# A change to a kernel

A Trainium2 kernel in raw Bass. Each change is traced through the code before it is run; then its result is given, and at the end why.

## The inputs

From the reference program:

~~~python
kernel_name = 'mk_pixart_seq_d2_seqx_r8_73e909'
~~~

The reference program's inputs, by name, type and shape:

~~~text
x: float32 [2, 512, 128]
ctx_1024: float32 [2, 77, 128]
cond_1024: float32 [2, 128]
L0_xcond_ln1_g: float32 [128]
L0_xcond_ln1_b: float32 [128]
L0_xcond_aff1_w: float32 [128, 256]
L0_xcond_aff1_b: float32 [256]
L0_xcond_ln2_g: float32 [128]
L0_xcond_ln2_b: float32 [128]
L0_xcond_aff2_w: float32 [128, 256]
L0_xcond_aff2_b: float32 [256]
L0_xcond_sa_qw: float32 [128, 128]
L0_xcond_sa_qb: float32 [128]
L0_xcond_sa_kw: float32 [128, 128]
L0_xcond_sa_kb: float32 [128]
L0_xcond_sa_vw: float32 [128, 128]
L0_xcond_sa_vb: float32 [128]
L0_xcond_sa_ow: float32 [128, 128]
L0_xcond_sa_ob: float32 [128]
L0_xcond_ca_qw: float32 [128, 128]
L0_xcond_ca_qb: float32 [128]
L0_xcond_ca_kw: float32 [128, 128]
L0_xcond_ca_kb: float32 [128]
L0_xcond_ca_vw: float32 [128, 128]
L0_xcond_ca_vb: float32 [128]
L0_xcond_ca_ow: float32 [128, 128]
L0_xcond_ca_ob: float32 [128]
L0_xcond_ffn_w1: float32 [128, 512]
L0_xcond_ffn_b1: float32 [512]
L0_xcond_ffn_w2: float32 [512, 128]
L0_xcond_ffn_b2: float32 [128]
L1_xcond_ln_gamma: float32 [128]
L1_xcond_ln_beta: float32 [128]
L1_xcond_Wq: float32 [128, 128]
L1_xcond_Wk: float32 [128, 128]
L1_xcond_Wv: float32 [128, 128]
L1_xcond_router_W: float32 [384, 3]
L1_xcond_router_b: float32 [3]
L1_xcond_e_w1: float32 [3, 384, 256]
L1_xcond_e_b1: float32 [3, 256]
L1_xcond_e_w2: float32 [3, 256, 128]
L1_xcond_e_b2: float32 [3, 128]
L1_xcond_gate_w1: float32 [384, 128]
L1_xcond_gate_b1: float32 [128]
L1_xcond_gate_w2: float32 [128, 128]
L1_xcond_gate_b2: float32 [128]
L1_xcond_out_w: float32 [128, 128]
L1_xcond_out_b: float32 [128]
~~~

## The kernel

This version passes the check below. Parts that the changes do not touch are left out, as marked.

~~~python
from contextlib import ExitStack
import concourse.bass as bass
from concourse import mybir
F32 = mybir.dt.float32
BF16 = mybir.dt.bfloat16
ALU = mybir.AluOpType
ACT = mybir.ActivationFunctionType
AX = mybir.AxisListType
B, L, D = 2, 512, 128
H, DH = 16, 8
LC = 77
DFF = 512
P = 128
QT = L // P
E, RH = 3, 256
RC = RH // P
NE = E * RC + 1
NF = DFF // P
EPS = 1e-5
SCALE = 1.0 / (DH ** 0.5)
SCALE1 = D ** -0.5
HEADS = 4
GROUPS = H // HEADS
PARTS = 3
Q_RUNS = [(0, 3), (1, 2), (2, 1)]
K_RUNS = [(None, 3), (None, 2), (None, 1)]
STACK_DMAS = 16 * 3
STRIP_DMAS = 16 * 2
DIRECT_DMAS = 16 * 6
STACK = 6 * DH
STRIP = 64
VECTORS = [("ln1_g", 1), ("ln1_b", 1), ("aff1_b", 2), ("ln2_g", 1), ("ln2_b", 1), ("aff2_b", 2),
           ("sa_qb", 1), ("sa_kb", 1), ("sa_vb", 1), ("sa_ob", 1), ("ca_qb", 1), ("ca_kb", 1),
           ("ca_vb", 1), ("ca_ob", 1), ("ffn_b1", DFF // P), ("ffn_b2", 1), ("ln_gamma", 1),
           ("ln_beta", 1), ("e_b1", E * RC), ("gate_b1", 1), ("gate_b2", 1), ("out_b", 1),
           ("cond", B)]
EARLY = [("vec", sum(n for _, n in VECTORS)), ("aff1_w", 2 * D), ("sa_qw", D), ("sa_kw", D),
         ("sa_vw", D)]
LATE = [("ctxT", B * LC), ("ca_kw", D), ("ca_vw", D), ("Wk", D), ("WqT", D), ("Wv", D),
        ("sa_ow", D), ("ca_qw", D), ("ca_ow", D), ("aff2_w", 2 * D), ("ffn_w1", DFF),
        ("ffn_w2", DFF), ("router_W", 3 * E), ("e_w1", 3 * E * RH), ("e_w2", E * RC * D),
        ("gate_w1", 3 * D), ("gate_w2", D), ("out_w", D)]
def places(fields):
    at, out = 0, {}
    for name, n in fields:
        out[name] = at
        at += n
    return out, at
VEC_AT, _ = places(VECTORS)
EARLY_AT, EARLY_N = places(EARLY)
LATE_AT, LATE_N = places(LATE)
SELF, CROSS = 0, 1
TWO_ONES = 1 + 0x3F80 / 2 ** 23
EVENTS = (4 * QT, 4)
WARM = 8
ROUND = ("M", 0, 1, "M", "V", "M", 2, "M", 3)
WITH_V = ROUND.index("V")
END = len(ROUND) - 1
HIDDEN_RING = (3, 6)
RING = 2 * GROUPS
def plan():
    steps = []
    pairs = [[(kind, b, g) for g in range(2 * r, 2 * r + 2)]
             for kind, b, r in ((SELF, 0, 0), (SELF, 0, 1), (SELF, 1, 0), (CROSS, 0, 0), (CROSS, 0, 1),
                                (SELF, 1, 1), (CROSS, 1, 0), (CROSS, 1, 1))]
    units = [unit for pair in pairs for unit in pair]
    rounds = [(u, kt) for u in units for kt in range(QT if u[0] == SELF else 1)]
    first_round = {u: n for n, (u, kt) in enumerate(rounds) if kt == 0}
    reached = {u for u in units if u[0] == SELF}
    todo = {u: list(range(EVENTS[u[0]])) for u in units}
    due = {}
    def maxima(n=1):
        for _ in range(n):
            ready = sorted((u for u in reached if todo[u]), key=lambda u: (u[0] == SELF, units.index(u)))
            if ready:
                u = ready[0]
                steps.append(("maxima", u, todo[u].pop(0)))
                if not todo[u]:
                    steps.append(("split",) + u)
    def put(n, place, *what):
        due.setdefault((n, place), []).extend(what)
    maxima(EVENTS[SELF])
    steps.append(("mrows",) + units[0])
    for _ in range(WARM):
        maxima()
        steps.append(("warm", 2))
    for n, (unit, kt) in enumerate(rounds):
        kind, b, g = unit
        if unit == (CROSS, 1, 0):
            due.clear()
            steps += [("values",) + rounds[n - 1] + (n - 1,), ("gather", SELF, 1, 1)]
            steps += [("ffn1", 0, 0), ("natural", SELF, 1, 1), ("normalise", SELF, 1, 1), ("ffn1", 0, 1)]
            steps += [("turn", SELF, 1), ("ffn1", 0, 2), ("project", SELF, 1), ("residual", SELF, 1)]
            steps += [("ffn1", 0, 3), ("queries", 1), ("rests", 1), ("strips", 1)]
            steps += [("ffn2", 0, c) for c in range(NF)]
            steps += [("norm", 1, 0), ("norm_back", 1, 0), ("context", 0), ("hidden_x", 0, 0)]
            steps += [("context_probs", 0), ("hidden_x", 0, 1), ("context_value", 0)]
            steps += [("hidden_ev", 0, 0), ("router", 0), ("hidden_ev", 0, 1)]
            reached |= {u for u in units if u[:2] == (CROSS, 1)}
            for c in range(2, NE):
                steps += hidden(0, c, c + 1)
                if c == 2:
                    steps += [("router_probs", 0)]
                maxima(EVENTS[CROSS])
                if c >= 3:
                    steps += [("mrows", CROSS, 1, c - 3)]
        if kt == (QT if kind == SELF else 1) - 1 and g % 2 == 1:
            r = g // 2
            put(n + 1, WITH_V + 1, ("gather", kind, b, r))
            put(n + 1, END, ("natural", kind, b, r))
            put(n + 2, 0, ("normalise", kind, b, r))
            if r == 1:
                put(n + 2, WITH_V - 1, ("turn", kind, b))
                put(n + 2, END, ("project", kind, b))
                put(n + 3, 0, ("residual", kind, b))
                if kind == SELF:
                    put(n + 3, 3, ("queries", b))
                    put(n + 3, WITH_V + 1, ("rests", b))
                    put(n + 3, WITH_V + 2, ("strips", b))
                    put(n + 6, 4, ("reach", b))
                else:
                    put(n + 4, 0, ("norm", 0, b))
                    put(n + 5, END, ("norm_back", 0, b))
        ahead = rounds[n + 2][0] if n + 2 < len(rounds) else unit
        if n + 2 < len(rounds) and rounds[n + 2][1] == 0 and ahead[0] + ahead[1] < 2:
            put(n, END if ahead[0] == CROSS else WITH_V + 1, ("mrows",) + ahead)
        if CROSS in (kind, ahead[0]):
            put(n, 3, ("warm", 1))
            put(n, WITH_V + 1, ("warm", 1))
        for place, token in enumerate(ROUND):
            for step in due.pop((n, place), []):
                if step[0] == "reach":
                    reached |= {u for u in units if u[:2] == (CROSS, step[1])}
                else:
                    steps.append(step)
            if token == "M":
                maxima()
            elif token == "V" and n and unit != (CROSS, 1, 0):
                steps.append(("values",) + rounds[n - 1] + (n - 1,))
            elif token == "V":
                if n == 0:
                    steps.append(("warm", 4))
            else:
                steps.append(("scores", unit, kt, n, token))
                steps.append(("exps", unit, kt, n, token))
    steps += [("values",) + rounds[-1] + (len(rounds) - 1,), ("gather", CROSS, 1, 1), ("spread", 0)]
    steps += [("natural", CROSS, 1, 1), ("normalise", CROSS, 1, 1), ("combine", 0, 0)]
    steps += [("turn", CROSS, 1), ("combine", 0, 1), ("project", CROSS, 1), ("residual", CROSS, 1)]
    steps += [("combine", 0, 2), ("norm", 0, 1)]
    steps += [("combine", 0, c) for c in range(3, E * RC)] + [("norm_back", 0, 1), ("routed", 0)]
    steps += [("ffn1", 1, c) for c in range(NF)] + [("out", 0)]
    steps += [("ffn2", 1, c) for c in range(NF)] + [("norm", 1, 1), ("norm_back", 1, 1)]
    steps += [("context", 1)] + [("hidden_x", 1, c) for c in range(4)]
    steps += [("context_probs", 1), ("hidden_x", 1, 4), ("context_value", 1), ("hidden_x", 1, 5)]
    steps += [("hidden_ev", 1, 0), ("router", 1)] + [("hidden_ev", 1, c) for c in range(1, 4)]
    steps += [("router_probs", 1), ("hidden_ev", 1, 4), ("hidden_ev", 1, 5)] + hidden(1, 6, NE)
    steps += [("spread", 1)] + [("combine", 1, c) for c in range(E * RC)] + [("routed", 1), ("out", 1)]
    return steps
def hidden(b, first, end):
    return [(half, b, c) for c in range(first, end) for half in ("hidden_x", "hidden_ev")]
def counts(steps):
    seen, out = {}, []
    for s in steps:
        k = s[0]
        out.append(seen.get(k, 0))
        seen[k] = out[-1] + 1
    return out
def block_program(nc, x_nat, x_T, early, late, router_b, e_b2, out_T):
    steps = plan()
    nth = counts(steps)
    TURNS = {"mrows": "mT_out", "natural": "o_out", "turn": "oT_out", "project": "x_out",
             "queries": "rest_qx", "norm": "n_normed", "norm_back": "nT_out0"}
    bank_reader, before = [], None
    for st, n in zip(steps, nth):
        turn = st[0] in TURNS and (not st[0].startswith("norm") or st[1:] == (0, 0)) and st[0] != "normalise"
        bank_reader.append((turn, before))
        if turn:
            before = (TURNS[st[0]], n + 1)
    event_at, ev = {}, 0
    for s in steps:
        if s[0] == "maxima":
            event_at[s[1:]] = ev
            ev += 1
    norm_nth = {s[1:]: nth[i] for i, s in enumerate(steps) if s[0] == "norm"}
    fill_nth = {s[1:]: nth[i] for i, s in enumerate(steps) if s[0] == "gather"}
    turn_nth = {s[1:]: nth[i] for i, s in enumerate(steps) if s[0] == "turn"}
    normalise_nth = {s[1:]: nth[i] for i, s in enumerate(steps) if s[0] == "normalise"}
    residual_nth = {s[1:]: nth[i] for i, s in enumerate(steps) if s[0] == "residual"}
    ROUNDS = sum(s[0] == "scores" for s in steps) // HEADS
    CROSS_1 = ROUNDS - GROUPS
    split_nth = {s[1:]: nth[i] for i, s in enumerate(steps) if s[0] == "split"}
    mrows_nth = {s[1:]: nth[i] for i, s in enumerate(steps) if s[0] == "mrows"}
    queries_nth = {s[1]: nth[i] for i, s in enumerate(steps) if s[0] == "queries"}
    with ExitStack() as ctx:
        def sb(name, shape, dt=F32):
            return ctx.enter_context(nc.sbuf_tensor(name, shape, dt))
        def psum(name, shape, dt=F32):
            return ctx.enter_context(nc.psum_tensor(name, shape, dt))
        def sem(name):
            return ctx.enter_context(nc.semaphore(name))
        xn = sb("xn", [P, B * QT, D])
        xT = sb("xT", [P, B, L])
        w_early = sb("w_early", [P, EARLY_N])
        w_late = sb("w_late", [P, LATE_N])
        rb_row = sb("rb_row", [1, E])
        b2_rows = sb("b2_rows", [E, D])
        ident = sb("ident", [P, P])
        ident16 = sb("ident16", [P, P], BF16)
        ones_row = sb("ones_row", [1, P])
        pick = sb("pick", [E, E, P])
        half = sb("half", [P, B * QT])
        stats = sb("stats", [P, B * QT, 6])
        mv = sb("mv", [P, B * QT, 2])
        rstd = sb("rstd", [P, B * QT])
        aff = sb("aff", [P, 2, 2, B])
        lnA = sb("lnA", [P, 2, B])
        lnB = sb("lnB", [P, 2, B])
        normed = sb("normed", [P, B * QT, D])
        xnT = sb("xnT", [P, B, L])
        QS = sb("QS", [P, B, H // 2, L], BF16)
        KS = sb("KS", [P, B, H // 2, L], BF16)
        QX = sb("QX", [P, B, H // 2, L], BF16)
        KX = sb("KX", [P, H // 2, B * LC], BF16)
        part = sb("part", [P, 2, PARTS, L], BF16)
        rest = sb("rest", [P, 2, L])
        partx = sb("partx", [P, PARTS, B * LC], BF16)
        restx = sb("restx", [P, B * LC])
        VS = sb("VS", [P, B * QT, H, 32])
        VX = sb("VX", [LC, B, H, 32])
        PT = sb("PT", [P, 2, HEADS, L])
        negm = sb("negm", [P, RING, QT, 2, 2])
        mrest = sb("mrest", [P, RING, QT, 2, 2])
        mpart = sb("mpart", [P, RING, QT, 2, PARTS, 2], BF16)
        mT = sb("mT", [PARTS * HEADS, 2, L], BF16)
        U = sb("U", [P, 2, L])
        rden = sb("rden", [P, 2, QT, 8])
        O = sb("O", [P, B, QT, D])
        OT = sb("OT", [P, L])
        csa = sb("csa", [P, 2])
        kT1 = sb("kT1", [P, B * LC])
        kfold = sb("kfold", [P, B * LC])
        v1 = sb("v1", [LC, B, D])
        hbias = sb("hbias", [P, E * RC + 1, B])
        rbias = sb("rbias", [P, B, E])
        hT = VS[:, :, :, :].rearrange("p (b a) h c -> p b (a h c)", b=B).rearrange("p b (f t) -> p b f t", t=L)
        s1 = sb("s1", [P, B, QT, LC])
        mx1 = sb("mx1", [P, B, QT])
        sum1 = sb("sum1", [P, B, QT])
        rec1 = sb("rec1", [P, B, QT])
        p1T = sb("p1T", [LC, B, L])
        evT = sb("evT", [P, B, L])
        lg = sb("lg", [P, B, QT, E])
        rmx = sb("rmx", [P, B, QT])
        rsum = sb("rsum", [P, B, QT])
        rrec = sb("rrec", [P, B, QT])
        prT = sb("prT", [E, B, L])
        eh = sb("eh", [P, B, E * RC + 1, L])
        rtT = PT[:, 0, 0:2, :]
        gT = PT[:, 0, 2:4, :]
        dT = PT[:, 1, 0:2, :]
        S = psum("S", [P, 3, 512])
        ST = psum("ST", [P, 3, 512])
        UP = psum("UP", [P, 512])
        MB = psum("MB", [P, 512])
        MB16 = MB[:, :].bitcast(BF16)
        def bank(b, i):
            return [ST[:, 0, :], ST[:, 1, :], ST[:, 2, :], UP[:, :],
                    S[:, 0, :], S[:, 1, :], S[:, 2, :], MB[:, :]][4 * b + i]
        def norm_bank(site, b, i):
            return MB[:, :] if (site, b) == (0, 0) else bank(b, i)
        def hidden_bank(b, c):
            if b == 0:
                return bank(0, c % HIDDEN_RING[0])
            return [bank(0, 2), bank(0, 3), bank(0, 0), bank(0, 1), bank(1, 0), bank(1, 1)][c % HIDDEN_RING[1]]
        scr_q = nc.dram_tensor("scr_q", [B, 6, P, L], BF16, kind="Internal").ap()
        scr_k = nc.dram_tensor("scr_k", [B, 6, P, L], BF16, kind="Internal").ap()
        scr_kx = nc.dram_tensor("scr_kx", [6, P, B * LC], BF16, kind="Internal").ap()
        def ve(name, i=0, n=1):
            at = EARLY_AT["vec"] + VEC_AT[name] + i
            return w_early[:, at:at + n]
        def we(name, i=0, n=D):
            at = EARLY_AT[name] + i * D
            return w_early[:, at:at + n]
        def wl(name, i=0, n=D):
            at = LATE_AT[name] + i * D
            return w_late[:, at:at + n]
        names = """ld_x ld_early ld_xT ld_late ld_small consts ones_set zeros_set
            aff_ready aff_out stats_out rstd_in rstd_out bn_out normed_out normT_ready xnT_out0 xnT_out1
            q_ready k_ready v_ready q1_out k1_out v_out q2_out k2_out rest_q rest_k q3_out k3_out
            stack_q0 stack_q1 stack_k0 stack_k1 stack_kx strips_0 strips_1 strips_qx00 strips_qx01 strips_qx10 strips_qx11
            ctx_ready ctx_v_ready kx1_out kx_rest kx2_out kx3_out strips_kx vx_out kT1_out v1_out
            mod_step kfold_out small_ready small_out
            s_ready max_out negm_out mp1 mp2 mparts mrows_ready mT_out mrows_in0 mrows_in1
            st_ready exp_out u_ready u_out nat_ready rden_out o_out turn_ready oT_out
            proj_ready x_out qx_ready qx1_out rest_qx qx2_out qx3_out
            n_ready n_stats n_aggr n_var n_rstd n_normed nT_ready nT_out0 nT_out1
            f_ready f_out f2_ready x3_out l_s_ready l_max l_sub l_exp l_sum l_rec l_p l_pT l_pT_out
            l_ev l_ev_out r_ready r_lg r_mx r_sub r_exp r_sum r_rec r_p r_pT r_pT_out
            e_ready e_out pb_ready e_scaled e2_ready rt_out g2_ready g_out d_ready d_out y_out
            stored""".split()
        s = {n: sem(n) for n in names}
        block = ctx.enter_context(nc.Block())
        def query_strips(eng, b, q):
            row = STRIP * q
            for i, times in Q_RUNS:
                eng.wait_ge(s[f"qx{i + 1}_out"], b + 1)
                for _ in range(times):
                    eng.dma_start(QX[row:row + DH, b, :, :], part[64 * q:64 * q + 64, 0, i, :]
                                  ).then_inc(s[f"strips_qx{b}{q}"], 16)
                    row += DH
        @block.sync
        def _(sp):
            sp.dma_start(xn[:, :, :], x_nat).then_inc(s["ld_x"], 16)
            sp.dma_start(w_early[:, :], early).then_inc(s["ld_early"], 16)
            sp.dma_start(w_late[:, :], late).then_inc(s["ld_late"], 16)
            sp.dma_start(xT[:, :, :], x_T).then_inc(s["ld_xT"], 16)
            sp.dma_start(rb_row[:, :], router_b).then_inc(s["ld_small"], 16)
            sp.dma_start(b2_rows[:, :], e_b2).then_inc(s["ld_small"], 16)
            def stack(scr, dense, runs, done):
                at = 0
                for first, times in runs:
                    if first is None:
                        src = dense[:, 0:times, :]
                    else:
                        src = dense[:, first:first + 1, :].to_broadcast([P, times, dense.shape[2]])
                    sp.dma_start(scr[at:at + times].rearrange("i p t -> p i t"), src).then_inc(done, 16)
                    at += times
            def strips(dst, scr, done):
                for q in range(2):
                    sp.dma_start(dst[STRIP * q:STRIP * q + STACK].rearrange("p k t -> p (k t)"),
                                 scr[:, 64 * q:64 * q + 64, :].rearrange("i (d k) t -> i d (k t)", d=DH)
                                 ).then_inc(done, 16)
            for b in range(B):
# ... lines 334 to 339 left out
                sp.wait_ge(s[f"stack_q{b}"], STACK_DMAS)
                strips(QS[:, b, :, :], scr_q[b], s[f"strips_{b}"])
                sp.wait_ge(s[f"stack_k{b}"], STACK_DMAS)
                strips(KS[:, b, :, :], scr_k[b], s[f"strips_{b}"])
                if b == 0:
                    sp.wait_ge(s["kx3_out"], 1)
                    stack(scr_kx, partx[:, :, :], K_RUNS, s["stack_kx"])
            sp.wait_ge(s["stack_kx"], STACK_DMAS)
            strips(KX[:, :, :], scr_kx, s["strips_kx"])
            for i, step in enumerate(steps):
                if step[0] == "mrows":
                    k, b, g = step[1:]
                    n = nth[i]
                    sp.wait_ge(s["mT_out"], n + 1)
                    dst = QS if k == SELF else QX
                    for q in range(2):
                        row = STRIP * q + STACK
                        sp.dma_start(dst[row:row + PARTS, b, 2 * g:2 * g + 2, :],
                                     mT[2 * PARTS * q:2 * PARTS * (q + 1), n % 2, :]
                                     ).then_inc(s[f"mrows_in{n % 2}"], 16)
                elif step[0] == "strips":
                    b = step[1]
                    query_strips(sp, b, 0)
# ... lines 363 to 367 left out
        def _(pool):
# ... lines 369 to 391 left out
            for i, step in enumerate(steps):
                if step[0] == "split":
# ... lines 394 to 405 left out
                    g.tensor_tensor(mpart[:, sl, :, :, 2, :], mrest[:, sl, :, :, :], mpart[:, sl, :, :, 1, :], ALU.subtract).then_inc(s["mparts"], 1)
                elif step[0] == "strips":
                    query_strips(pool, step[1], 1)
                elif step[0] == "norm":
                    b = step[2]
                    pool.wait_ge(s["n_var"], nth[i] + 1)
# ... lines 412 to 414 left out
        def _(pe):
# ... lines 416 to 427 left out
            for b in range(B):
                pe.wait_ge(s[f"xnT_out{b}"], 1)
                mm(ST[:, 2 * b, :] if b else S[:, 0, :], we("sa_qw"), xnT[:, b, :], start=True, stop=True).then_inc(s["q_ready"], 1)
                mm(S[:, 1 + b, :], we("sa_kw"), xnT[:, b, :], start=True, stop=True).then_inc(s["k_ready"], 1)
                if b:
# ... lines 433 to 465 left out
            def maxima(unit, e):
                kind, b, g = unit
                n = event_at[unit, e]
                if n == 0:
                    pe.wait_ge(s["rest_q"], 1)
                    pe.wait_ge(s["rest_k"], 1)
                    pe.wait_ge(s["ones_set"], 8)
                if kind == SELF:
                    pe.wait_ge(s[f"strips_{b}"], 2 * STRIP_DMAS)
                else:
                    for q in range(2):
                        pe.wait_ge(s[f"strips_qx{b}{q}"], DIRECT_DMAS)
# ... lines 478 to 483 left out
                r = slice(STRIP * p, STRIP * p + STACK)
                if kind == SELF:
                    i, jj = e // 4, e // 2 % 2
                    last = mm(S[:, n % 3, :], QS[r, b, 2 * g + jj, i * P:(i + 1) * P],
                              KS[r, b, 2 * g + jj, :], start=True, stop=True)
                else:
                    for t in range(2):
                        for jj in range(2):
# ... lines 492 to 496 left out
            def scores(unit, kt, n, j):
# ... lines 498 to 510 left out
                block = 2 * g + j // 2
                if kind == SELF:
                    mm(ST[:, k % 3, :], KS[r, b, block, kt * P:(kt + 1) * P], QS[r, b, block, :],
                       start=True, stop=True).then_inc(s["st_ready"], 1)
                else:
                    mm(ST[0:LC, k % 3, :], KX[r, block, b * LC:(b + 1) * LC], QX[r, b, block, :],
                       start=True, stop=True).then_inc(s["st_ready"], 1)
            def values(unit, kt, n):
                kind, b, g = unit
                nk = QT if kind == SELF else 1
                first = g % 2 == 0 and kt == 0
                final = g % 2 == 1 and kt == nk - 1
                w = fill_nth[kind, b, g // 2]
                if first:
                    if w:
                        pe.wait_ge(s["u_out"], w)
                    else:
                        pe.wait_ge(s["v_out"], 2 * B)
                    if kind == CROSS:
                        pe.wait_ge(s["vx_out"], 2)
                        if b == 1:
                            pe.wait_ge(s["r_pT_out"], 1)
                pe.wait_ge(s["exp_out"], HEADS * (n + 1))
                for j in range(HEADS):
                    h = HEADS * g + j
                    if kind == SELF:
                        last = mm(UP[32 * j:32 * j + 32, :], VS[:, b * QT + kt, h, :], PT[:, n % 2, j, :],
                                  start=first, stop=final)
                    else:
                        last = mm(UP[32 * j:32 * j + 32, :], VX[:, b, h, :], PT[0:LC, n % 2, j, :],
                                  start=first, stop=final)
                last.then_inc(s["u_ready"], 1)
            for i, step in enumerate(steps):
                kind = step[0]
                turn, before = bank_reader[i]
                turn = turn or kind == "warm"
                if turn and before:
                    pe.wait_ge(s[before[0]], before[1])
                elif turn:
                    pe.wait_ge(s["kT1_out"], 1)
                    pe.wait_ge(s["kx_rest"], 1)
                if kind == "maxima":
                    maxima(*step[1:])
                elif kind == "warm":
                    for _ in range(step[1]):
                        mm(MB[:, :], KS[:, 0, 0, 0:P], KS[:, 0, 0, :], start=True, stop=True)
# ... lines 557 to 560 left out
                elif kind == "mrows":
# ... lines 562 to 566 left out
                    last.then_inc(s["mrows_ready"], 1)
                elif kind == "natural":
                    n = nth[i]
                    pe.wait_ge(s["u_out"], n + 1)
                    for t in range(QT):
                        last = nc.tensor.transpose(MB[:, t * P:(t + 1) * P], U[:, n % 2, t * P:(t + 1) * P], ident[:, :])
                    last.then_inc(s["nat_ready"], 1)
                elif kind == "turn":
                    pe.wait_ge(s["o_out"], normalise_nth[step[1:] + (1,)] + 1)
                    for t in range(QT):
                        last = nc.tensor.transpose(MB[:, t * P:(t + 1) * P], O[:, step[2], t, :], ident[:, :])
                    last.then_inc(s["turn_ready"], 1)
                elif kind == "project":
                    pe.wait_ge(s["oT_out"], nth[i] + 1)
                    mm(MB[:, :], wl("sa_ow" if step[1] == SELF else "ca_ow"), OT[:, :], start=True, stop=True).then_inc(s["proj_ready"], 1)
                elif kind == "queries":
                    b = step[1]
                    pe.wait_ge(s["x_out"], residual_nth[SELF, b] + 1)
                    mm(MB[:, :], wl("ca_qw"), xT[:, b, :], start=True, stop=True).then_inc(s["qx_ready"], 1)
                elif kind == "norm":
                    site, b = step[1:]
                    if site == 0:
                        pe.wait_ge(s["x_out"], residual_nth[CROSS, b] + 1)
                        if b == 1:
                            pe.wait_ge(s["max_out"], len(event_at))
                    else:
                        pe.wait_ge(s["x3_out"], b + 1)
                    for t in range(QT):
                        last = nc.tensor.transpose(norm_bank(site, b, 0)[:, t * P:(t + 1) * P], xT[:, b, t * P:(t + 1) * P], ident[:, :])
                    last.then_inc(s["n_ready"], 1)
                elif kind == "norm_back":
                    site, b = step[1:]
                    pe.wait_ge(s["n_normed"], norm_nth[site, b] + 1)
# ... lines 600 to 602 left out
                elif kind == "ffn1":
# ... lines 604 to 608 left out
                    elif b == 0 and c == 3:
                        pe.wait_ge(s["u_out"], fill_nth[SELF, 1, 1] + 1)
                    mm(bank(b, c), wl("ffn_w1", c), xnT[:, b, :], start=True, stop=True).then_inc(s["f_ready"], 1)
                elif kind == "ffn2":
                    b, c = step[1:]
                    pe.wait_ge(s["f_out"], NF * (b + 1) if c == 0 else NF * b + c + 1)
                    last = mm(bank(b, 3), wl("ffn_w2", c), hT[:, b, c, :], start=(c == 0), stop=(c == NF - 1))
                    if c == NF - 1:
# ... lines 617 to 682 left out
        def _(act):
            a = nc.scalar.activation
            def first_part(ps, bias, dense, out_sem):
                a(dense, ps, ACT.Identity, bias=bias).then_inc(out_sem, 1)
# ... lines 687 to 690 left out
            def values_out(b):
                act.wait_ge(s["v_ready"], b + 1)
                act.wait_ge(s["ones_set"], 8)
                dst = VS[:, b * QT:(b + 1) * QT, :, :].rearrange("p a (r s j) c -> p (a r) s j c", s=2, j=HEADS)
                src = UP[:, :].rearrange("p (ar s j d) -> p ar s j d", s=2, j=HEADS, d=DH)
                for sl in range(2):
                    nc.scalar.copy(dst[:, :, sl, :, 16 * sl:16 * sl + DH], src[:, :, sl, :, :]).then_inc(s["v_out"], 1)
# ... lines 698 to 716 left out
            for i, step in enumerate(steps):
                kind = step[0]
                if kind == "exps":
                    unit, kt, n, j = step[1:]
                    rows = P if unit[0] == SELF else LC
                    if n >= 2 and j == 0:
                        act.wait_ge(s["u_ready"], n - 1)
# ... lines 724 to 732 left out
                elif kind == "gather":
# ... lines 734 to 738 left out
                    nc.scalar.copy(U[:, n % 2, :], UP[:, :]).then_inc(s["u_out"], 1)
                elif kind == "turn":
                    act.wait_ge(s["turn_ready"], nth[i] + 1)
                    if nth[i]:
                        act.wait_ge(s["proj_ready"], nth[i])
                    nc.scalar.copy(OT[:, :], MB[:, :]).then_inc(s["oT_out"], 1)
                elif kind == "queries":
                    b = step[1]
                    act.wait_ge(s["qx_ready"], b + 1)
                    for name, count in [("strips_qx00", DIRECT_DMAS), ("strips_qx01", DIRECT_DMAS)] if b else [("stack_q1", STACK_DMAS)]:
                        act.wait_ge(s[name], count)
                    first_part(MB[:, :], ve("ca_qb"), part[:, 0, 0, :], s["qx1_out"])
                elif kind == "norm_back":
                    site, b = step[1:]
                    act.wait_ge(s["nT_ready"], norm_nth[site, b] + 1)
                    if site == 0:
                        scale, bias = lnA[:, 1, b:b + 1], lnB[:, 1, b:b + 1]
                    else:
                        scale, bias = ve("ln_gamma"), ve("ln_beta")
                    a(xnT[:, b, :], norm_bank(site, b, 1), ACT.Identity, bias=bias, scale=scale).then_inc(s[f"nT_out{b}"], 1)
# ... lines 759 to 787 left out
        def _(dve):
# ... lines 789 to 807 left out
            def later_parts(ps, bias, dense, rem, n, outs):
                first, r, second, third = [s[x] for x in outs]
                dve.wait_ge(first, n)
                v.scalar_tensor_tensor(rem, ps, bias, dense[:, 0, :], ALU.add, ALU.subtract).then_inc(r, 1)
                dve.wait_ge(r, n)
                v.tensor_copy(dense[:, 1, :], rem).then_inc(second, 1)
                dve.wait_ge(second, n)
                v.tensor_tensor(dense[:, 2, :], rem, dense[:, 1, :], ALU.subtract).then_inc(third, 1)
            Q_OUTS = ("q1_out", "rest_q", "q2_out", "q3_out")
            K_OUTS = ("k1_out", "rest_k", "k2_out", "k3_out")
# ... lines 818 to 837 left out
            for i, step in enumerate(steps):
                kind = step[0]
                if kind == "maxima":
# ... lines 841 to 846 left out
                    dve.wait_ge(s["s_ready"], n + 1)
                    if k == SELF:
                        v.tensor_reduce(negm[:, slot, e // 4, e % 2, e // 2 % 2:e // 2 % 2 + 1], S[:, n % 3, :], AX.X,
                                        ALU.max, negate=True).then_inc(s["max_out"], 1)
                    else:
                        c = 2 * (e // 2)
                        v.tensor_reduce(negm[:, slot, c:c + 2, e % 2, :],
                                        S[:, n % 3, 0:4 * LC].rearrange("p (t jj k) -> p t jj k", t=2, jj=2), AX.X,
                                        ALU.max, negate=True).then_inc(s["max_out"], 1)
                elif kind == "normalise":
                    n = nth[i]
                    k, b, r = step[1:]
# ... lines 859 to 861 left out
                    dve.wait_ge(s["rden_out"], n + 1)
                    if k == CROSS and r == 0:
                        dve.wait_ge(s["turn_ready"], turn_nth[SELF, b] + 1)
                    for sl in range(2):
                        o = O[:, b, :, :].rearrange("p t (r s j d) -> p t r s j d", r=2, s=2, j=HEADS)[:, :, r, sl, :, :]
# ... lines 867 to 869 left out
                    last.then_inc(s["o_out"], 1)
                elif kind == "residual":
                    k, b = step[1:]
                    n = nth[i]
# ... lines 874 to 876 left out
                    v.scalar_tensor_tensor(xT[:, b, :], MB[:, :], csa[:, k:k + 1], xT[:, b, :], ALU.add, ALU.add).then_inc(s["x_out"], 1)
                elif kind == "rests":
                    b = step[1]
                    later_parts(MB[:, :], ve("ca_qb"), part[:, 0, :, :], rest[:, 0, :], b + 1,
                                ("qx1_out", "rest_qx", "qx2_out", "qx3_out"))
                elif kind == "norm":
                    site, b = step[1:]
                    n = nth[i]
# ... lines 885 to 893 left out
                    v.tensor_scalar(rstd[:, b * QT:(b + 1) * QT], mv[:, b * QT:(b + 1) * QT, 1], EPS, None, ALU.add).then_inc(s["n_var"], 1)
                elif kind == "norm_back":
                    site, b = step[1:]
                    dve.wait_ge(s["n_rstd"], norm_nth[site, b] + 1)
# ... lines 898 to 958 left out
def e_w1(wl, c, part):
    if c == E * RC:
        return wl("gate_w1", part)
    return wl("e_w1", (part * E + c // RC) * RC + c % RC)
def router_w(w_late, part):
    at = LATE_AT["router_W"] + part * E
    return w_late[:, at:at + E]
def last_round(steps, gather):
    _, kind, b, r = gather
    return max(s[3] for s in steps if s[0] == "values" and s[1] == (kind, b, 2 * r + 1))
def modulation(dve, v, s, aff, lnA, lnB, ps, ve, site, bias, g, bb, out_sem):
    for i in range(2):
        last = v.tensor_scalar(aff[:, site, i, :], ps[:, B * i:B * i + B], ve(bias, i), None, ALU.add)
    last.then_inc(s["mod_step"], 1)
    dve.wait_ge(s["mod_step"], 2 * site + 1)
    v.tensor_scalar(lnA[:, site, :], aff[:, site, 0, :], ve(g), None, ALU.mult)
    v.tensor_scalar(lnB[:, site, :], aff[:, site, 0, :], ve(bb), None, ALU.mult).then_inc(s["mod_step"], 1)
    dve.wait_ge(s["mod_step"], 2 * site + 2)
    v.tensor_tensor(lnB[:, site, :], lnB[:, site, :], aff[:, site, 1, :], ALU.add).then_inc(out_sem, 1)
def kernel(**inputs):
# ... lines 979 to 989 left out
    def wide(w):
        n = w.shape[0] // P
        return w.reshape(n, P, -1).transpose(1, 0, 2).reshape(P, -1)
    vec = np.concatenate([(a["cond_1024"] if n == "cond" else a[n]).reshape(k, P).T for n, k in VECTORS], axis=1)
    late = dict(a, ctxT=a["ctx_1024"].reshape(B * LC, D).T, WqT=a["Wq"].T, ffn_w2=wide(a["ffn_w2"]),
                router_W=wide(a["router_W"]), gate_w1=wide(a["gate_w1"]),
                e_w1=a["e_w1"].reshape(E, 3, P, RH).transpose(2, 1, 0, 3).reshape(P, -1),
                e_w2=wide(a["e_w2"].reshape(E * RH, D)))
    feeds = {
        "x_nat": a["x"].reshape(B * QT, P, D).transpose(1, 0, 2),
        "x_T": a["x"].transpose(2, 0, 1),
        "early": np.concatenate([vec if n == "vec" else a[n] for n, _ in EARLY], axis=1),
        "late": np.concatenate([late[n] for n, _ in LATE], axis=1),
        "router_b": a["router_b"].reshape(1, E),
# ... lines 1004 to 1007 left out
    args = [nc.dram_tensor(k, v.shape, mybir.dt.from_np(v.dtype), kind="ExternalInput").ap() for k, v in feeds.items()]
    out = nc.dram_tensor("out_T", (B, D, L), F32, kind="ExternalOutput").ap()
# ... lines 1010 to 1013 left out
~~~

## The check

Each version is built for the chip and then run in the instruction-level simulator with its race detector on. The run must end, and the outputs must be finite and agree with the reference within bounds. A version can fail by a data race, a semaphore race, a deadlock, NaN or inf, wrong values, a read of memory that it has not written, or a refusal by the build. The simulator fills memory that was never written with NaN and refuses most reads of bytes that still belong to an earlier tile.

## Change 1, to the kernel above

~~~diff
--- before.py
+++ after.py
@@ -107,20 +107,25 @@
         if kt == (QT if kind == SELF else 1) - 1 and g % 2 == 1:
             r = g // 2
             put(n + 1, WITH_V + 1, ("gather", kind, b, r))
-            put(n + 1, END, ("natural", kind, b, r))
-            put(n + 2, 0, ("normalise", kind, b, r))
-            if r == 1:
+            if (kind, r) == (SELF, 1):
+                put(n + 1, END, ("natural", kind, b, r))
+                put(n + 2, 0, ("normalise", kind, b, r))
                 put(n + 2, WITH_V - 1, ("turn", kind, b))
                 put(n + 2, END, ("project", kind, b))
                 put(n + 3, 0, ("residual", kind, b))
-                if kind == SELF:
-                    put(n + 3, 3, ("queries", b))
-                    put(n + 3, WITH_V + 1, ("rests", b))
-                    put(n + 3, WITH_V + 2, ("strips", b))
-                    put(n + 6, 4, ("reach", b))
-                else:
-                    put(n + 4, 0, ("norm", 0, b))
-                    put(n + 5, END, ("norm_back", 0, b))
+                put(n + 3, 3, ("queries", b))
+                put(n + 3, WITH_V + 1, ("rests", b))
+                put(n + 3, WITH_V + 2, ("strips", b))
+                put(n + 6, 4, ("reach", b))
+            else:
+                put(n + 2, 3, ("natural", kind, b, r))
+                put(n + 2, WITH_V, ("normalise", kind, b, r))
+            if (kind, r) == (CROSS, 1):
+                put(n + 2, END, ("turn", kind, b))
+                put(n + 3, 3, ("project", kind, b))
+                put(n + 3, WITH_V, ("residual", kind, b))
+                put(n + 4, 0, ("norm", 0, b))
+                put(n + 5, END, ("norm_back", 0, b))
         ahead = rounds[n + 2][0] if n + 2 < len(rounds) else unit
         if n + 2 < len(rounds) and rounds[n + 2][1] == 0 and ahead[0] + ahead[1] < 2:
             put(n, END if ahead[0] == CROSS else WITH_V + 1, ("mrows",) + ahead)
~~~

### Trace

1. The diff has one hunk, inside `plan()`.
 - (SELF, r=1) keeps all its old places: `natural` at (n+1, END), `normalise` at (n+2, 0), `turn` at (n+2, 3), and so on up to `reach` at (n+6, 4).
 - Every other pair moves `natural` from (n+1, 8) to (n+2, 3), and `normalise` from (n+2, 0) to (n+2, 4).
 - (CROSS, 1) also moves `turn` to (n+2, 8), `project` to (n+3, 3) and `residual` to (n+3, 4). `norm` and `norm_back` keep their places.
 - Touched: the order of steps on PE, ACT and DVE, the PSUM bank `MB`, the buffers `U`, `rden`, `O`, `OT` and `xT`, and the semaphores `nat_ready`, `rden_out`, `o_out`, `turn_ready`, `oT_out`, `proj_ready` and `x_out`. No shape or operand changes.

2. Place semantics. `ROUND = ("M", 0, 1, "M", "V", "M", 2, "M", 3)` gives `WITH_V` = 4 and `END` = 8. The loop `for place, token in enumerate(ROUND)` appends the due steps of a place first and handles the token afterwards. Place 3 therefore emits its due list and then a `maxima`. Place 4 emits its due list and then `values`.

3. Round numbers. SELF units take 4 rounds and CROSS units take 1. The pairs give S,0,g0..3 at rounds 0-15, S,1,g0..1 at 16-23, C,0,g0..3 at 24-27, S,1,g2..3 at 28-35, and C,1,g0..3 at 36-39. The condition `g % 2 == 1` at the last `kt` fires at n = 7, 15, 23, 25, 27, 35, 37 and 39.
 - n=7: `gather` (8,5), `natural` (9,3), `normalise` (9,4).
 - n=15: unchanged.
 - n=23: `gather` (24,5), `natural` (25,3), `normalise` (25,4).
 - n=25: `gather` (26,5), `natural` (27,3), `normalise` (27,4).
 - n=27: `gather` (28,5), `natural` (29,3), `normalise` (29,4), `turn` (29,8), `project` (30,3), `residual` (30,4), `norm` (31,0), `norm_back` (32,8).
 - n=35: entries at 36 and later go in `due.clear()` at unit (CROSS,1,0), which emits that chain by hand.
 - n=37: `gather` (38,5), `natural` (39,3), `normalise` (39,4). All of these still fire, since round 39 exists.
 - n=39: its entries would fall at round 40 and later, and the explicit tail emits them instead.
 No step is lost.

4. Does a later `natural` read a `U` slot that has been overwritten? `U[:, n % 2, :]` has two slots. Gathers 2, 3 and 4 (rounds 24, 26, 28) are read by naturals in rounds 25, 27 and 29. Each read is listed before the next gather, so even the same slot is one full gather away. The ACT wait for slot reuse is among the omitted gather lines. The listed order gives no overlap, so nothing here decides the verdict.

5. Who may write `MB` after `natural`? `TURNS` maps `natural` to `o_out`, so after a natural with index m, `before` is ("o_out", m+1). The next step that writes `MB` waits for it through `pe.wait_ge(s[before[0]], before[1])`. `warm` is included by `turn = turn or kind == "warm"`. The count `o_out` rises only in the DVE step `normalise`, at `last.then_inc(s["o_out"], 1)`. Overwriting `MB` early is therefore closed off. The price is that PE stops at any `MB` writer between `natural` and `normalise`, so the question is what stands between them now.

6. Round 9 as the first trip. The due list of (9,3) is [natural], followed by `maxima`, then `normalise`, then `values`. After round 0, warms are added only when `CROSS in (kind, ahead[0])`. Round 9 is SELF and rounds[11] is SELF, so no warm appears. PE issues the natural and then the maxima matmul without waiting for `o_out`. DVE reduces that maxima and then normalises. No cycle forms here.

7. Round 25 as a middle trip. Its unit is (CROSS,0,1), so `put(n, 3, ("warm", 1))` runs in iteration 25. The natural was put into (25,3) in iteration 23, and `setdefault(...).extend` preserves that order, so the list is [natural(SELF,1,0), warm]. If a unit is ready, the token at place 3 then adds a maxima. On PE and DVE the emitted order becomes natural, warm, maxima, normalise, values.

8. Is a maxima really ready at (25,3)? There are 8 SELF units with 16 events, 128 in all. Before round 0 come 16 + 8 = 24. Rounds 0-20 have four M tokens each, which is 84, making 108. Round 21 takes two more before `reach` at (21,4), making 110. The four CROSS units of b=0 then add 16 events, served first: 2 in round 21, then 4 each in rounds 22, 23 and 24, making 14. Round 25 takes the 15th at place 0 and the 16th at place 3. Even if that count were off by one, 18 SELF events would remain. The maxima exists.

9. Each engine at that point:
 - PE, in program order: the natural's transposes increment `nat_ready`. The warm then waits for `o_out` at (index of this natural)+1. The maxima matmuls are behind that wait.
 - DVE, in program order: the maxima step runs `dve.wait_ge(s["s_ready"], n + 1)`, with n the index of this event. Only afterwards does it reach `normalise`, which gives `o_out`.
 Can `s_ready` reach n+1 otherwise? Each event has one PE step and earlier events supply only n. The increment line lies in the partly omitted body of PE `maxima`, but the DVE reduction reads `S[:, n % 3, ...]`, which PE fills in that very step. Can `o_out` come from elsewhere? Normalise index equals natural index, and its increment sits behind the DVE maxima. So PE waits for DVE and DVE waits for PE. The cycle has no exit and no timing dependence.

10. Did the old places avoid it? There `natural` was at (24,8) and `normalise` at (25,0). Only the scores and exps of place 8 stood between them, and no warm or maxima, because due steps precede the M token at place 0. The cycle is created by the move.

11. Remaining places. Round 27 has the same [natural, warm] list, followed by an M with SELF events left, and repeats the pattern. In rounds 29 and 30 neither the unit nor the one ahead is CROSS, so no warm intervenes. `project` (30,3), maxima, `residual` (30,4) runs without an `MB` writer between. `turn` (29,8) follows `normalise` (29,4), so its `o_out` wait is satisfiable. `norm` (31,0) follows `residual`. None of these is reached.

12. Weighing. Round 25 comes before every other suspicious place and the cycle depends only on program order. The forecast is a hang: PE is held on `o_out` at the warm, and DVE on `s_ready` at the maxima. No race or wrong value was found ahead of it.

Verdict before the run: it deadlocks (chance of passing: 2 in 100).

### Result

The version deadlocked.

~~~text
DeadlockException: Deadlock detected!
simulate(): machine quiescent with 14 timeline(s) still parked — deadlock:
  Core 0: DVE waits for PE, PE waits for DVE.
  Core 0: DVE is stuck at I-3165 (TensorReduce, kernel.py:858): s_ready (Sem155) is 125 and must be >= 126. PE I-1442 (Matmult, kernel.py:498) would add 1, but comes 6 instructions after I-1434, where PE is stuck; 34 more instructions would add to it.
  Core 0: PE is stuck at I-1434 (Matmult, kernel.py:561): o_out (Sem171) is 2 and must be >= 3. DVE I-3170 (TensorTensor, kernel.py:873) would add 1, but comes 3 instructio
~~~

## Trying a fix

Steps 7 to 9 found it: the round-25 `warm`, PE I-1434, needs `o_out` 3 while DVE I-3165 needs `s_ready` 126 from the maxima behind it. The message is cut after I-3170. Putting that `warm` ahead of `natural` breaks the cycle; reordering its `put` also covers rounds 27 and 39 and keeps the moved places.

~~~diff
--- before.py
+++ after.py
@@ -131,5 +131,5 @@
             put(n, END if ahead[0] == CROSS else WITH_V + 1, ("mrows",) + ahead)
         if CROSS in (kind, ahead[0]):
-            put(n, 3, ("warm", 1))
+            due.setdefault((n, 3), []).insert(0, ("warm", 1))
             put(n, WITH_V + 1, ("warm", 1))
         for place, token in enumerate(ROUND):
~~~

In rounds 25, 27 and 39 the warm now waits only for the reader that `natural` would await anyway. PE can then issue `natural` and the maxima before DVE reaches `normalise`; the next `warm` is at place 5, behind it. `project` and `residual` in round 30 have no `MB` writer between them. The step counts stay equal. The risk left is a left-out `U` wait or a race that the hang hid. Chance of passing: 90 in 100.

The patched version passed the check.

The run confirms that the one reordered `put` ends the deadlock, and the check found no second fault behind it; the patched version was not run on a chip. The patch cures the fault: it keeps every wait, every warm and the moved places, and gives up only the warm's place behind `natural`. Round 27 needed the cure as well. In round 39 no maxima is left, so its order did no harm.

## Why change 1 failed

The deciding rule comes from the code: each engine walks `steps` in order, and a wait holds back all that follows it on that engine. Before the change, `normalise` at (25, 0) was listed ahead of that place's maxima, so DVE freed `MB` without needing any PE step behind the one that waited for `o_out`. A chip would hang too: the Trainium skill's "Debugging Trainium Hangs" names unsatisfiable semaphore waits as a cause. A chip was not run.

The trace in hindsight. Step 9 decided it, on the order found in step 7 and the count in step 8. The 34 further increments in the message are the 18 SELF events left plus the 16 CROSS events of b=1.

Step 10 is false in "Only the scores and exps of place 8 stood between them". In the old plan (24, 8) also held `mrows` of (CROSS, 0, 2), since rounds[26] starts that unit. It writes `MB` and waits for `o_out`, yet no maxima preceded `normalise` at (25, 0), so the step's conclusion stands.

Step 4 and the increment in step 9 rested partly on left-out lines; the message supplies the latter. Step 11 is false in placing a maxima between `project` and `residual` in round 30. By the count of step 8, the 18 SELF events left after (25, 3) are used up by the end of round 29, and the CROSS events of b=1 come only at round 36. Its conclusion that no `MB` writer stands between the two holds. The failing version never reached the pattern in round 27, which step 11 also names.

To carry over. When a step that takes over a shared bank is moved in a static schedule, list every step that lands between it and the step that frees the bank. Check whether the freeing engine must first pass a wait that only a step behind the blocked engine's wait can satisfy.
